# A change to a kernel

A Trainium2 kernel in raw Bass. Each change is traced through the code before it is run; then its result is given, and at the end why.

## The inputs

From the reference program:

~~~python
kernel_name = 'mk_perceiver_d2_seqx_r2_98d705'
~~~

The reference program's inputs, by name, type and shape:

~~~text
x: float32 [4, 128, 512]
ctx_1024: float32 [4, 2048, 512]
mask_1x1xSxS2_bk0: bool [1, 1, 128, 2048]
L0_xattn_Wq: float32 [512, 512]
L0_xattn_bq: float32 [512]
L0_xattn_Wk: float32 [512, 512]
L0_xattn_bk: float32 [512]
L0_xattn_Wv: float32 [512, 512]
L0_xattn_bv: float32 [512]
L0_xattn_Wo: float32 [512, 512]
L0_xattn_bo: float32 [512]
L0_attn_w_attn: float32 [512, 2056]
L0_attn_w_proj: float32 [1024, 512]
L0_attn_ln_w: float32 [64]
L0_ffn_rw1: float32 [512, 2048]
L0_ffn_rb1: float32 [2048]
L0_ffn_rw2: float32 [2048, 8]
L0_ffn_rb2: float32 [8]
L0_ffn_w1: float32 [8, 512, 2048]
L0_ffn_b1: float32 [8, 2048]
L0_ffn_w2: float32 [8, 2048, 512]
L0_ffn_b2: float32 [8, 512]
L1_xattn_Wq: float32 [512, 512]
L1_xattn_bq: float32 [512]
L1_xattn_Wk: float32 [512, 512]
L1_xattn_bk: float32 [512]
L1_xattn_Wv: float32 [512, 512]
L1_xattn_bv: float32 [512]
L1_xattn_Wo: float32 [512, 512]
L1_xattn_bo: float32 [512]
L1_xattn_gamma: float32 [512]
L1_xattn_beta: float32 [512]
L1_attn_ln_w: float32 [512]
L1_attn_ln_b: float32 [512]
L1_attn_tmk: float32 [512]
L1_attn_tmv: float32 [512]
L1_attn_tmr: float32 [512]
L1_attn_decay_w: float32 [512]
L1_attn_Wk: float32 [512, 512]
L1_attn_Wv: float32 [512, 512]
L1_attn_Wr: float32 [512, 512]
L1_attn_Wo: float32 [512, 512]
L1_ffn_router_w: float32 [512, 8]
L1_ffn_router_b: float32 [8]
L1_ffn_we_gate: float32 [8, 512, 512]
L1_ffn_we_up: float32 [8, 512, 512]
L1_ffn_we_down: float32 [8, 512, 512]
~~~

## The kernel

This version passes the check below. Parts that the changes do not touch are left out, as marked.

~~~python
from contextlib import ExitStack
import numpy as np
import concourse.bass as bass
from concourse import mybir
from concourse.alu_op_type import AluOpType as ALU
ACT = mybir.ActivationFunctionType
AX = mybir.AxisListType
F32 = mybir.dt.float32
F32R = mybir.dt.float32r
U8 = mybir.dt.uint8
U32 = mybir.dt.uint32
P = 128
D = 512
C = D // P
NB = 4
# ... lines 16 to 18 left out
HD = D // HEADS
# ... lines 20 to 23 left out
NE = 8
# ... lines 25 to 27 left out
class Mem:
    def __init__(self, nc, ctx, stage, spent):
        self.nc, self.ctx, self.stage = nc, ctx, stage
        self.sems = []
        ctx.callback(lambda: spent.extend(self.sems))
    def sb(self, name, shape, dt=F32):
        return self.ctx.enter_context(self.nc.sbuf_tensor(f"{self.stage}_{name}", shape, dt))
# ... lines 35 to 42 left out
    def __init__(self, engine, sem, turn=0, per_turn=0):
        self.engine, self.sem, self.base, self.n = engine, sem, turn * per_turn, 0
    def then(self, ins):
        self.mark(ins)
        self.engine.wait_ge(self.sem, self.base + self.n)
# ... lines 48 to 52 left out
def f32(ap):
    return ap.bitcast(F32)
def three_products(pe, out, w_hi, w_lo, m_hi, m_lo, start, stop, check=True):
    pe.matmul(out, w_hi, m_hi, start=start, stop=False, skip_group_check=not check)
    pe.matmul(out, w_hi, m_lo, start=False, stop=False, skip_group_check=not check)
    return pe.matmul(out, w_lo, m_hi, start=False, stop=stop, skip_group_check=not check)
def keep_busy(pe, k, bank, n):
    for _ in range(2 * n):
        pe.matmul(bank[:, 0:2 * P], k["warm"][:, 0:P], k["warm"][:], start=True, stop=True)
# ... lines 62 to 79 left out
def finish_rows(nc, dve, k, squared, n, twice=False):
# ... lines 81 to 109 left out
def after(engine, sem, n):
    if n > 0:
        engine.wait_ge(sem, n)
def stage_cross(nc, k, name, t, L, x, x_in, mask, norm, prefetch):
# ... lines 114 to 121 left out
    LAG = 2
# ... lines 123 to 127 left out
    with ExitStack() as ctx:
# ... lines 129 to 163 left out
        var_done, std_done, xn_done, x_turned, xT_done = (sem(s) for s in ("var", "std", "xn_done", "x_turned", "xT_done"))
# ... lines 165 to 170 left out
        a_turned, aT_done, out_made, out_read = (sem(s) for s in ("a_turned", "aT_done", "out_made", "out_read"))
        done, acc_scaled, early_scaled, early_joined, late_joined = (sem(s) for s in ("done", "acc_scaled", "early_scaled", "early_joined", "late_joined"))
        ps = k["ps"]
        S, TB, OB, KV = ps[0:4], ps[4:6], ps[6], ps[7]
        QB = (S[2], OB, TB[1], TB[0])
        YB = (KV, KV, KV, S[3])
        HALF = C * D // 2
# ... lines 178 to 184 left out
        if norm:
            gamma_row, beta_row = spare[:, 2, :], spare[:, 3, :]
            y = (spare[:, 0, :], spare[:, 1, :], spare[:, 3, :], pr[:, 0, 0, :])
            yvar, ystd, summed, squared = (sem(s) for s in ("yvar", "ystd", "summed", "squared"))
        with nc.Block() as block:
            @block.sync
            def _(sp):
                if x_in is not None:
                    for i in range(2):
                        part_of = slice(i * HALF, (i + 1) * HALF)
# ... lines 195 to 227 left out
            def _(pool):
                clear_spent(nc, k["spent"])
                def low_part(g, c):
                    pool.wait_ge(chi_done, C * g + c + 1)
                    nc.gpsimd.tensor_tensor(clo[g % 2][:, c, :], raw[:, c, :], f32(chi[g % 2][:, c, :]), ALU.subtract) \
                        .then_inc(clo_done, 1)
# ... lines 234 to 278 left out
            def _(pe):
# ... lines 280 to 294 left out
                def project_v(g, n):
# ... lines 296 to 302 left out
                    to = TB[at] if at < LAG else KV
# ... lines 304 to 323 left out
                def scores(u):
# ... lines 325 to 330 left out
                    for i, (q_part, k_part) in enumerate(((qhi, khi), (qhi, klo), (qlo, khi))):
                        for h in range(HPT):
                            rows = slice(h * HD, (h + 1) * HD)
# ... lines 334 to 454 left out
            def _(dve):
# ... lines 456 to 488 left out
                    nc.vector.tensor_scalar(manyr, k["ones"][:], many[:, 0:1], None, ALU.mult).then_inc(any_done, 1)
# ... lines 490 to 524 left out
                def keep_output(u):
# ... lines 526 to 532 left out
                    to = acc[:, b % 2, :] if i == 0 else part[:, i % 2, :]
# ... lines 534 to 545 left out
                def fold_max(g):
# ... lines 547 to 550 left out
                    new, here = low_run[:, i % 2, :], nmax[:, b % 2, i, :]
# ... lines 552 to 837 left out
        S = {}
# ... lines 839 to 844 left out
        ps, ps2 = k["ps"], k["ps2"]
# ... lines 846 to 1271 left out
def stage_experts(nc, k, name, t, x, x_out, xg, od, layer, prefetch, second):
    HT = HID // P if layer == 0 else C
    GR = HT // C
    MORE = (2 * TOK - 1) // P
    NT = NE + MORE
    NG = NT * GR
    RW = 7 if layer == 0 else 6
    PAIRS = 5
    EARLY_LANDED = 0 if layer == 0 else 2
# ... lines 1281 to 1286 stand in the diff
        stream = [(0, 0), (0, 1)]
        for g in range(2, NG):
# ... lines 1289 to 1297 left out
    place = {block: n for n, block in enumerate(stream)}
    ps_of = k["ps"]
    with ExitStack() as ctx:
# ... lines 1301 to 1311 left out
        whi = [k["home"][0]] + [m.sb(f"whi{i + 1}", [P, n, C * D], F32R) for i, n in enumerate(sizes)]
        wlo = [k["home"][1]] + [m.sb(f"wlo{i + 1}", [P, n, C * D], F32R) for i, n in enumerate(sizes)]
        def part_of(tiles, kind, g):
            if first:
                return tiles[kind][:, g % 2, :]
            at = place[kind, g] % PAIRS
            return tiles[at // 2][:, at % 2, :]
# ... lines 1319 to 1325 stand in the diff
            return (hhi if c < 2 else hlo)[:, c % 2, :]
        ob = m.sb("ob", [P, 2, D])
        mv, ve = k["mv"], k["ve"][:, 0, :]
        std, rstd = m.sb("std", [P, NB]), m.sb("rstd", [P, NB])
        if first:
            rw1 = big[:].rearrange("p (g c h) -> p g c h", g=GR, c=C)
# ... lines 1332 to 1334 left out
            router = [tile[:].rearrange("p (c h) -> p c h", c=C) for tile in k["land"]] + [rw1[:, g] for g in range(2, GR)]
            b1, b1_more = m.sb("b1", [P, NE * HT]), m.sb("b1_more", [P, MORE, HT])
            b2, weT = m.sb("b2", [NE, D]), xn[0:NE, 3, :]
            we2, we = m.sb("we2", [P, NB, 2, NE]), m.sb("we", [P, NB, NE])
        else:
            raw = own_places
        RT = HT if first else C
# ... lines 1342 to 1358 stand in the diff
        prob = m.sb("prob", [P, NB, 2])
        number, first_slot, more_slot = m.sb("number", [P, NE]), m.sb("first_slot", [P, NE]), m.sb("more_slot", [P, NE])
        full, tile_no = m.sb("full", [P, NE, 3]), m.sb("tile_no", [P, MORE, NE])
        before = m.sb("before", [P, P])
        chosen, taken, seen = m.sb("chosen", [P, NB, 2, NE]), m.sb("taken", [P, NB, NE]), m.sb("seen", [P, NB + 1, NE])
# ... lines 1364 to 1367 left out
        slot_of, slot_f, slot_i = m.sb("slot_of", [P, NB, 2, NE]), m.sb("slot_f", [P, NB, 2]), m.sb("slot_i", [P, NB * 2], U32)
        owner, owner_f, owner_i = m.sb("owner", [P, MORE, NE]), m.sb("owner_f", [P, MORE]), m.sb("owner_i", [P, MORE], U32)
# ... lines 1370 to 1376 stand in the diff
        hi_done, lo_done = [m.sem(f"hi{i}") for i in range(KINDS)], [m.sem(f"lo{i}") for i in range(KINDS)]
        x_turned, xhi_done, xlo_done = m.sem("x_turned"), m.sem("xhi"), m.sem("xlo")
        hid_made, up_made, kept, h_turned, silu_done = (m.sem(n) for n in ("hid", "up", "kept", "h_turned", "silu"))
        hhi_done, hlo_done, out_made, out_kept = (m.sem(n) for n in ("hhi", "hlo", "out_made", "out_kept"))
# ... lines 1381 to 1392 stand in the diff
                owners = {}
                def load(n):
                    kind, g = stream[n]
                    if n >= RW:
                        old_kind, old_g = stream[n - RW]
                        sp.wait_ge(lo_done[old_kind], old_g + 1)
                    i, r = g // GR, g % GR
                    src = t[names[kind]][i * GR + r] if i < NE else \
# ... lines 1401 to 1445 left out
                for i, src in enumerate(prefetch):
                    place_n = max(n for n in range(len(stream)) if n % RW == own - 2 + i)
                    kind, g = stream[place_n]
# ... lines 1449 to 1478 left out
                    nc.gpsimd.tensor_tensor(xn_lo[:, b, :], xn[:, b, :], f32(xn_hi[:, b, :]), ALU.subtract).then_inc(s_["xn_lo"], 1)
# ... lines 1480 to 1491 left out
            def _(pe):
# ... lines 1493 to 1511 left out
                def to_logits(rows, g, n):
                    if first:
                        pe.wait_ge(s_["h_read"], C * (g + 1))
                    for q in range(C):
                        if not first and q < 2:
                            pe.wait_ge(s_["xT"], q + 1)
                        elif not first:
                            pe.wait_ge(s_["xT_late"], q - 1)
# ... lines 1520 to 1540 left out
                keep_busy(pe, k, ps[4], 12 if first else 8)
                pe.wait_ge(s_["cut"], 9)
                pe.wait_ge(s_["taken"], 1)
# ... lines 1544 to 1569 stand in the diff
                    for b in range(NB):
                        last = pe.transpose(ps[7][0:NE, b * P:(b + 1) * P], we[:, b, :], k["ident"][:])
                    last.then_inc(s_["we_turned"], 1)
# ... lines 1573 to 1577 left out
                def join_late(l):
                    pe.wait_ge(out_kept, EARLY + l + 1)
                    if l == 0:
                        pe.wait_ge(s_["late_kept"], LATE)
                        pe.wait_ge(xlo_done, NT)
                        if first:
                            pe.wait_ge(s_["b_in"], 32)
                            pe.wait_ge(s_["weT"], 1)
                    for b in range(NB):
# ... lines 1587 to 1590 left out
                        if l == LATE - 1:
                            last.then_inc(s_["y_made"], 1)
                def turn_x(i):
                    for c, (a, b) in enumerate(CHUNK):
                        if i == a:
                            pe.wait_ge(xg_in[c], 16)
                    after(pe, xlo_done, i)
                    for c in range(C):
                        last = pe.transpose(XB[:, c * P:(c + 1) * P], rows_in[:, i - 1, c * P:(c + 1) * P], k["ident"][:])
# ... lines 1600 to 1618 stand in the diff
                    if first:
                        after(pe, silu_done, g - 1)
                    else:
                        after(pe, hlo_done, g)
                    to = TB[g % 2] if first else TB[0]
                    for r in range(C):
                        last = pe.transpose(to[:, r * P:(r + 1) * P], hc[:, g % 2, r * P:(r + 1) * P], k["ident"][:])
# ... lines 1626 to 1645 stand in the diff
                            after(pe, kept, g - 1)
                            expand(HB[g % 2], 0, g).then_inc(hid_made, 1)
                        if 1 <= g <= NG:
# ... lines 1649 to 1652 left out
                        if g % GR == 2 and g // GR + 1 < NT:
# ... lines 1654 to 1658 left out
                        if g == GR - 1:
                            turn_weights()
                else:
                    for g in range(NG + 1):
                        if g == 1:
                            turn_h(0)
                        if g < NG:
                            after(pe, silu_done, g)
# ... lines 1667 to 1681 stand in the diff
                            join_late(0)
                        if g >= 1:
                            contract(g - 1)
                join_late(LATE - 1)
                def first_values():
                    pe.wait_ge(k["ahead"]["lo"], 2)
# ... lines 1688 to 1695 left out
            def _(act):
                def high(kind, g):
# ... lines 1698 to 1704 left out
                    elif n >= PAIRS:
                        old_kind, old_g = stream[n - PAIRS]
                        act.wait_ge((hid_made, up_made, out_made)[old_kind], old_g + 1)
                    elif n == PAIRS - 1:
                        act.wait_ge(x_turned, 2)
                    nc.scalar.copy(part_of(whi, kind, g), raw[n % RW]).then_inc(hi_done[kind], 1)
                def high_x(i):
                    act.wait_ge(x_turned, i + 1)
                    if first:
# ... lines 1714 to 1720 stand in the diff
                    act.wait_ge(x_turned, 1 if first else 2)
                    nc.scalar.copy(late_T[:, l, :], LB[l][:]).then_inc(s_["late_kept"], 1)
                def store(i):
# ... lines 1724 to 1726 left out
                def high_rows():
                    for b in range(NB):
                        act.wait_ge(s_["xn"], b + 1)
                        nc.scalar.copy(xn_hi[:, b, :], xn[:, b, :]).then_inc(s_["xn_hi"], 1)
                def high_router(g):
# ... lines 1732 to 1736 left out
                    nc.scalar.copy(whi[1][:, g % 2, :].rearrange("p (c h) -> p c h", c=C), router[g]).then_inc(rhi_done, 1)
                if first:
                    high_router(0)
                    for c in range(C):
                        act.wait_ge(s_["turned"], c + 1)
                        nc.scalar.copy(xT_hi(c), ps[c][:]).then_inc(s_["xThi"], 1)
# ... lines 1743 to 1754 left out
                else:
                    high_rows()
                    for c in (2, 3):
                        act.wait_ge(s_["turned"], c + 1)
                        nc.scalar.copy(xT[:, c, :], ps[c][:]).then_inc(s_["xT_late"], 1)
# ... lines 1760 to 1767 left out
                def late_distances():
                    act.wait_ge(s_["low_slots"], 1)
                    for b in range(NB):
                        for i, to in enumerate((late_of, late_2nd)):
                            nc.scalar.activation(to[:, :, b * P:(b + 1) * P], in_late[:], ACT.Abs, bias=low_slot[:, b, i:i + 1]) \
                                .then_inc(s_["late_apart"], 1)
                def late_shares():
                    act.wait_ge(s_["late_apart"], 2 * NB)
                    act.wait_ge(s_["low_prob"], 1)
                    for b in range(NB):
                        for i, to in enumerate((late_of, late_2nd)):
                            nc.scalar.activation(to[:, :, b * P:(b + 1) * P], to[:, :, b * P:(b + 1) * P], ACT.Relu,
# ... lines 1780 to 1785 stand in the diff
                    for g in range(NG + 2):
                        if g < NG:
                            act.wait_ge(hid_made, g + 1)
                            after(act, h_turned, g - 1)
                            nc.scalar.copy(hc[:, g % 2, :], HB[g % 2][:]).then_inc(kept, 1)
                        if 1 <= g <= NG:
# ... lines 1792 to 1794 left out
                            if j == NE * GR:
                                act.wait_ge(s_["b1_more"], 16 * MORE)
# ... lines 1797 to 1814 left out
                    for n, i in enumerate((1, 0)):
                        act.wait_ge(hid_made, NG - 1 + n)
                        act.wait_ge(k["landed"][i], 16 * ahead_landings[i])
                        nc.scalar.copy(k["home"][0][:, n, :], k["land"][i][:]).then_inc(k["ahead"]["hi"], 1)
# ... lines 1819 to 1822 left out
                else:
                    for g in range(NG + 1):
# ... lines 1825 to 1828 left out
                        if g >= 1:
                            act.wait_ge(h_turned, g)
                            after(act, out_made, g - 2)
# ... lines 1832 to 1842 stand in the diff
                            high(2, g)
                        if g >= 1:
                            act.wait_ge(out_made, g)
                            after(act, od_done[(g - 1) % 2], 16 * ((g - 1) // 2))
# ... lines 1847 to 1853 stand in the diff
            def _(dve):
                s = Steps(dve, s_["dstep"])
                dve.wait_ge(s_["std"], 1)
                s.then(nc.vector.reciprocal(rstd[:], std[:]))
                for b in range(NB):
                    nc.vector.tensor_scalar(xn[:, b, :], x[:, b, :], mv[:, b, 0:1], rstd[:, b:b + 1],
                                            ALU.subtract, ALU.mult).then_inc(s_["xn"], 1)
# ... lines 1861 to 1867 left out
                for c in range(C):
                    if first:
                        dve.wait_ge(s_["xThi"], c + 1)
                        nc.vector.tensor_tensor(xT_lo(c), ps[c][:], f32(xT_hi(c)), ALU.subtract).then_inc(s_["xT"], 1)
# ... lines 1872 to 1874 left out
                def low(kind, g):
                    n = place[kind, g]
                    dve.wait_ge(hi_done[kind], g + 1)
                    nc.vector.tensor_tensor(part_of(wlo, kind, g), raw[n % RW], f32(part_of(whi, kind, g)), ALU.subtract).then_inc(lo_done[kind], 1)
# ... lines 1879 to 1897 left out
                nc.vector.tensor_tensor(gap[:], best[:, :, 1], best[:, :, 0], ALU.subtract).then_inc(s_["gap"], 1)
# ... lines 1899 to 1901 left out
                s.then(nc.vector.tensor_tensor(chosen[:], number[:].unsqueeze(1).unsqueeze(1).to_broadcast([P, NB, 2, NE]),
                                               bidf[:, :, 0:2].unsqueeze(3).to_broadcast([P, NB, 2, NE]), ALU.is_equal))
                nc.vector.tensor_tensor(taken[:], chosen[:, :, 0, :], chosen[:, :, 1, :], ALU.add).then_inc(s_["taken"], 1)
                dve.wait_ge(s_["taken"], 1)
                s.mark(nc.vector.tensor_copy(seen[:, 1, :], taken[:, 0, :]))
                s.mark(nc.vector.tensor_tensor(pair[:], taken[:, 2, :], taken[:, 3, :], ALU.add))
                s.then(nc.vector.tensor_tensor(seen[:, 2, :], taken[:, 0, :], taken[:, 1, :], ALU.add))
# ... lines 1909 to 1922 stand in the diff
                s.then(nc.vector.tensor_tensor_scan(extra_end[:], k["ones"][:, 0:NE], extra[:], 0.0, ALU.mult, ALU.add))
                s.then(nc.vector.tensor_tensor(extra_at[:], extra_end[:], extra[:], ALU.subtract))
                s.then(nc.vector.scalar_tensor_tensor(out=jump[:], in0=extra_at[:], scalar=float(P), in1=more_slot[:],
                                                      op0=ALU.mult, op1=ALU.add))
                s.then(nc.vector.scalar_tensor_tensor(out=slot2[:], in0=rank[:], scalar=float(P),
# ... lines 1928 to 1933 left out
                def find_owners():
                    s.then(nc.vector.tensor_tensor(owner[:], extra_end[:].unsqueeze(1).to_broadcast([P, MORE, NE]), tile_no[:], ALU.is_le))
                    s.then(nc.vector.tensor_reduce(owner_f[:], owner[:], AX.X, ALU.add))
                    nc.vector.tensor_scalar(owner_i[:], owner_f[:], float(NE - 1), None, ALU.min).then_inc(s_["owners"], 1)
                def probabilities():
                    dve.wait_ge(s_["e2"], 1)
                    s.then(nc.vector.tensor_scalar_add(e1[:], e2[:], 1.0))
                    s.then(nc.vector.reciprocal(prob[:, :, 0], e1[:]))
                    s.then(nc.vector.tensor_tensor(prob[:, :, 1], e2[:], prob[:, :, 0], ALU.mult))
                    if not first:
                        nc.vector.tensor_scalar(low_prob[:], prob[:], -1.0, None, ALU.mult).then_inc(s_["low_prob"], 1)
                def low_part(kind, c):
                    at = slice(c * D, (c + 1) * D)
                    n = place[kind, 0]
                    dve.wait_ge(hi_done[kind], 1)
                    nc.vector.tensor_tensor(part_of(wlo, kind, 0)[:, at], raw[n % RW][:, at], f32(part_of(whi, kind, 0)[:, at]), ALU.subtract) \
                        .then_inc(lo_part if c < C - 1 else lo_done[kind], 1)
                def low_first_x():
                    dve.wait_ge(x_turned, 1)
                    nc.vector.tensor_copy(xTlo[:, 0, :], XLO[0][:]).then_inc(xlo_done, 1)
                def weigh_pairs():
                    if first:
                        s.then(nc.vector.tensor_tensor(we2[:], chosen[:], prob[:].unsqueeze(3).to_broadcast([P, NB, 2, NE]), ALU.mult))
                        nc.vector.tensor_tensor(we[:], we2[:, :, 0, :], we2[:, :, 1, :], ALU.add).then_inc(s_["we"], 1)
                    s.then(nc.vector.tensor_scalar(kept_f[:], slot_f[:], float(EARLY * P), None, ALU.is_lt))
                    s.mark(nc.vector.tensor_tensor(kept_prob[:], kept_f[:], prob[:], ALU.mult))
                    s.then(nc.vector.tensor_tensor(back_f[:], kept_f[:], slot_f[:], ALU.mult))
                    nc.vector.tensor_copy(back_i[:], back_f[:].rearrange("p b k -> p (b k)")).then_inc(s_["probs"], 1)
                def keep_weights():
                    if first:
                        dve.wait_ge(s_["we_turned"], 1)
                        dve.wait_ge(s_["scattered"], 16 * 2 * NB)
# ... lines 1966 to 1974 stand in the diff
                    last.then_inc(xlo_done, 1)
                def keep_out(i):
                    dve.wait_ge(out_made, GR * (i + 1))
                    after(dve, od_done[i % 2], 16 * (i // 2))
                    nc.vector.tensor_copy(ob[:, i % 2, :], OB[i % 2][:]).then_inc(out_kept, 1)
                def low_ahead():
                    for n, i in enumerate((1, 0)):
                        dve.wait_ge(hid_made, NG - 1 + n)
                        dve.wait_ge(k["ahead"]["hi"], n + 1)
                        nc.vector.tensor_tensor(k["home"][1][:, n, :], k["land"][i][:], f32(k["home"][0][:, n, :]), ALU.subtract) \
                            .then_inc(k["ahead"]["lo"], 1)
# ... lines 1986 to 1996 left out
                def add_late():
                    if not first:
                        dve.wait_ge(s_["late_near"], 2 * NB)
                    for l in range(LATE):
                        nc.vector.tensor_tensor(late_of[:, l, :], late_of[:, l, :], late_2nd[:, l, :], ALU.add).then_inc(s_["late_made"], 1)
                if first:
                    probabilities()
                    low_first_x()
                    late_by_comparison()
                    add_late()
                    find_owners()
                    weigh_pairs()
# ... lines 2009 to 2023 stand in the diff
                            keep_weights()
                        if 1 <= g <= NG:
                            j = g - 1
                            dve.wait_ge(silu_done, j + 1)
                            after(dve, out_made, j - 1)
                            nc.vector.tensor_copy(hhi[:, j % 2, :], act_h[:, j % 2, :]).then_inc(hhi_done, 1)
                            dve.wait_ge(hhi_done, j + 1)
                            nc.vector.tensor_tensor(hlo[:, j % 2, :], act_h[:, j % 2, :], f32(hhi[:, j % 2, :]), ALU.subtract) \
                                .then_inc(hlo_done, 1)
# ... lines 2033 to 2042 left out
                        if g >= 2 and (g - 2) % GR == GR - 1:
                            keep_out((g - 2) // GR)
                else:
                    for g in range(NG + 1):
                        if g >= 1:
# ... lines 2048 to 2070 stand in the diff
                    if not first:
                        add_back(b)
                    dve.wait_ge(s_["y_made"], b + 1)
# ... lines 2074 to 2079 left out
def stage_rwkv(nc, k, t, x, x_out, prefetch):
    KINDS = 3
    with ExitStack() as ctx:
# ... lines 2083 to 2087 left out
        hi, lo = ([m.sb(f"{n}{i}", [P, C, NB, P], F32R) for i in range(KINDS)] for n in ("hi", "lo"))
# ... lines 2089 to 2091 left out
        whi, wlo = ([tile[:, i, :].rearrange("p (c n) -> p c n", c=C) for i in range(2)]
                    + [m.sb(f"{n}{i}", [P, C, D], F32R)[:] for i in range(2, KINDS + 1)] for n, tile in zip(("whi", "wlo"), k["home"]))
# ... lines 2094 to 2103 left out
        s_ = {n: m.sem(n) for n in ("c_in", "dstep", "std", "zn", "turned", "zT", "decay", "rise", "blend", "hi", "lo",
                                    "whi", "wlo", "v_made", "vT", "k_made", "kv", "state", "shi", "slo", "r_made", "r", "o_made",
                                    "rate", "done", "stored", "grown", "xz", "summed", "squared")}
        w_in = [m.sem(f"w_in{i}") for i in range(KINDS + 1)]
        ps = k["ps"]
# ... lines 2109 to 2224 left out
                    nc.vector.tensor_tensor(wlo[i][:], raw[i % 2], f32(whi[i][:]), ALU.subtract).then_inc(s_["wlo"], 1)
# ... lines 2226 to 2232 left out
                    nc.vector.tensor_tensor(lo[i][:, c], blend[:, c % 2], f32(hi[i][:, c]), ALU.subtract).then_inc(s_["lo"], 1)
# ... lines 2234 to 2280 left out
def build(nc, t, out, stages=99):
    def dram(name, shape, dt=F32):
        return nc.dram_tensor(name, shape, dt, kind="Internal").ap()
    slots = (NE + (2 * TOK - 1) // P) * P
    xg, od = dram("slot_rows", (slots, D)), dram("slot_outputs", (slots, D))
    with ExitStack() as ctx:
        k = {
            "ident": ctx.enter_context(nc.sbuf_tensor("ident", [P, P], F32)),
            "ones": ctx.enter_context(nc.sbuf_tensor("ones", [P, P], F32)),
            "warm": ctx.enter_context(nc.sbuf_tensor("warm", [P, 2 * P], F32R)),
            "stats": ctx.enter_context(nc.sbuf_tensor("row_stats", [P, NB, 6], F32)),
            "mv": ctx.enter_context(nc.sbuf_tensor("row_mv", [P, NB, 2], F32)),
            "ve": ctx.enter_context(nc.sbuf_tensor("row_ve", [P, 2, NB], F32)),
            "low_mean": ctx.enter_context(nc.sbuf_tensor("low_mean", [P, NB], F32)),
            "row_var": ctx.enter_context(nc.sbuf_tensor("row_var", [P, NB], F32)),
            "home": [ctx.enter_context(nc.sbuf_tensor(n, [P, 2, C * D], F32R)) for n in ("home_hi", "home_lo")],
            "land": [ctx.enter_context(nc.sbuf_tensor(f"land{i}", [P, C * D], F32)) for i in range(2)],
            "landed": [nc.alloc_semaphore(f"landed{i}") for i in range(2)],
            "landings": [0, 0],
            "ahead": {n: nc.alloc_semaphore(f"ahead_{n}") for n in ("hi", "lo", "v")},
            "spent": [],
# ... lines 2302 to 2310 stand in the diff
            nxt = (t["L1_attn_Wv"],) if layer == 1 else (t["L0_attn_w_attn"][:, :, 0:D], t["L0_attn_w_attn"][:, :, D:2 * D])
            stage_cross(nc, k, f"c{layer}", t, f"L{layer}_xattn_", rows, x_in, mask, layer == 1, nxt)
# ... lines 2313 to 2380 left out
~~~

## The check

Each version is built for the chip and then run in the instruction-level simulator with its race detector on. The run must end, and the outputs must be finite and agree with the reference within bounds. A version can fail by a data race, a semaphore race, a deadlock, NaN or inf, wrong values, a read of memory that it has not written, or a refusal by the build. The simulator fills memory that was never written with NaN and refuses most reads of bytes that still belong to an earlier tile.

## Change 1, to the kernel above

~~~diff
--- before.py
+++ after.py
@@ -1281,6 +1281,7 @@
     first = layer == 0
     LATE = 2
     EARLY = NT - LATE
+    PICKED = 1 if layer == 0 else 3
     names = ("L0_ffn_w1", "L0_ffn_w2") if first else ("L1_ffn_we_gate", "L1_ffn_we_up", "L1_ffn_we_down")
     KINDS = len(names)
     if first:
@@ -1319,7 +1320,8 @@
         xn, xT = m.sb("xn", [P, NB, D]), m.sb("xT", [P, C, TOK])
         xThi, xTlo = m.sb("xThi", [P, 2, C * P], F32R), m.sb("xTlo", [P, 2, C * P], F32R)
         hc, act_h = xT[:, 0:2, :], xT[:, 2:4, :]
-        hhi, hlo = m.sb("hhi", [P, 2, C * P], F32R), m.sb("hlo", [P, 2, C * P], F32R)
+        h4 = m.sb("h4", [P, 4, C * P], F32R)
+        hhi, hlo = h4[:, 0:2, :], h4[:, 2:4, :]
         def xT_hi(c):
             return (xThi if c < 2 else xTlo)[:, c % 2, :]
         def xT_lo(c):
@@ -1342,17 +1344,18 @@
         rw2, rw2_wide = m.sb("rw2", [P, RT, NE]), ob[:, 1, 0:RT * HD].rearrange("p (j e) -> p j e", j=RT)
         rb2, fold = m.sb("rb2", [P, NE]), m.sb("fold", [P, NE])
         part = ob[:, 0, :]
-        here = hlo[:, 0, :].rearrange("p (b t) -> p b t", b=NB)
+        here = hlo[:, 0, :].rearrange("p (b t) -> p b t", b=NB) if first else \
+            h4[:].rearrange("p i n -> p (i n)")[:, 0:NB * PICKED * P].rearrange("p (b t) -> p b t", b=NB)
+        picked = k["ps4"][:].rearrange("p (c n) -> p c n", c=C)
         xn_hi, xn_lo = (tile[KINDS - 1][:, 1 if first else 0, :].rearrange("p (b d) -> p b d", b=NB) for tile in (whi, wlo))
         XLO = (ps_of[4], ps_of[5])
-        here_next = hlo[:, 1, :].rearrange("p (b t) -> p b t", b=NB)
         late_of, late_2nd = rows_in[:, 9:9 + LATE, :], rows_in[:, 9 + LATE:9 + 2 * LATE, :]
         late_T = xn[:, 0:LATE, :]
         in_tile, in_late = m.sb("in_tile", [P, P]), m.sb("in_late", [P, LATE, P])
         kept_f, back_f, back_i = m.sb("kept_f", [P, NB, 2]), m.sb("back_f", [P, NB, 2]), m.sb("back_i", [P, NB * 2], U32)
         kept_prob = m.sb("kept_prob", [P, NB, 2])
         table, lo_part = m.sb("table", [P, 1]), m.sem("lo_part")
-        low_slot, turn, low_prob = (m.sb(n, [P, NB, 2]) for n in ("low_slot", "turn", "low_prob"))
+        low_slot, low_prob, turn = m.sb("low_slot", [P, NB, 2]), m.sb("low_prob", [P, NB, 2]), m.sb("turn", [P, NB, 3])
         logit, rank = m.sb("logit", [P, NB, NE]), m.sb("rank", [P, NB, NE])
         best, bidx, bidf = m.sb("best", [P, NB, 8]), m.sb("bidx", [P, NB, 8], U32), m.sb("bidf", [P, NB, 8])
         gap, e2, e1 = m.sb("gap", [P, NB]), m.sb("e2", [P, NB]), m.sb("e1", [P, NB])
@@ -1370,7 +1373,7 @@
         raw_in = [m.sem(f"raw{i}") for i in range(RW)]
         s_ = {n: m.sem(n) for n in ("rw_in", "b_in", "wide", "folds", "xThi", "here", "late_made", "probs", "late_turned", "late_kept", "dstep", "std", "xn", "turned", "xT", "h_made", "h_read", "logits_made",
                                     "logits_kept", "logits", "gap", "e2", "filled", "cut", "taken", "seen", "ranked", "slots", "owners", "scattered",
-                                    "we", "we_turned", "weT", "y_made", "y_added", "b1_more", "out", "stored", "summed", "squared", "low_slots", "next", "late_apart", "low_prob", "late_near", "xn_hi", "xn_lo", "xT_late")}
+                                    "we", "we_turned", "weT", "y_made", "y_added", "b1_more", "out", "stored", "summed", "squared", "low_slots", "late_apart", "low_prob", "late_near", "xn_hi", "xn_lo", "xT_late")}
         xg_in = [m.sem(f"xg{i}") for i in range(4)]
         r1_in = [m.sem(f"r1_in{i}") for i in range(GR)]
         rhi_done, rlo_done = m.sem("rhi"), m.sem("rlo")
@@ -1381,12 +1384,13 @@
         od_done = [m.sem(f"od{i}") for i in range(2)]
         back_in = [m.sem(f"back{i}") for i in range(NB)]
         RWN = 48 if first else 32
-        CHUNK = ((1, 3), (3, 7), (7, 11), (11, NT)) if first else ((2, 4), (4, 7), (7, 11), (11, NT))
+        CHUNK = ((1, 3), (3, 7), (7, 11), (11, NT)) if first else ((3, 4), (4, 7), (7, 11), (11, NT))
         ps = k["ps"]
         HB, TB, OB, XB = ps[0:2], ps[2:4], ps[4:6], ps[6]
         LB = (ps[7], ps[5] if first else ps[3])
         GB, UB = ps[0], ps[1]
         JB = (ps[0], ps[1], ps[6], ps[7])
+        CB = ps[5] if first else ps[2]
         with nc.Block() as block:
             @block.sync
             def _(sp):
@@ -1544,26 +1548,26 @@
                 pe.matmul(ps[6][:, 0:NB * NE], before[:], taken[:].rearrange("p b e -> p (b e)"), start=True, stop=False)
                 pe.wait_ge(s_["seen"], 2)
                 pe.matmul(ps[6][:, 0:NB * NE], k["ones"][:], seen[:, 0:NB, :].rearrange("p b e -> p (b e)"), start=False, stop=True)
-                pe.matmul(ps[5][:, 0:NE], k["ones"][:], seen[:, NB, :], start=True, stop=True).then_inc(s_["ranked"], 1)
-                keep_busy(pe, k, ps[4], 2)
-                def place(i, taker, b):
-                    for to, rows in ((XB, xn_hi), (XLO[i], xn_lo)):
-                        for c in range(C):
-                            last = pe.matmul(to[:, c * P:(c + 1) * P], rows[:, b, c * P:(c + 1) * P], taker[:, b, :],
-                                             start=(b == 0 and c == 0), stop=(b == NB - 1), skip_group_check=True)
-                    return last
+                pe.matmul(CB[:, 0:NE], k["ones"][:], seen[:, NB, :], start=True, stop=True).then_inc(s_["ranked"], 1)
+                keep_busy(pe, k, ps[4] if first else ps[3], 4)
                 def place_first():
                     for b in range(NB):
                         pe.wait_ge(s_["here"], b + 1)
                         pe.wait_ge(s_["xn_lo"], b + 1)
-                        last = place(0, here, b)
+                        for to, rows in ((XB, xn_hi), (XLO[0], xn_lo)):
+                            for c in range(C):
+                                last = pe.matmul(to[:, c * P:(c + 1) * P], rows[:, b, c * P:(c + 1) * P], here[:, b, :],
+                                                 start=(b == 0 and c == 0), stop=(b == NB - 1), skip_group_check=True)
                     last.then_inc(x_turned, 1)
-                def place_next():
-                    pe.wait_ge(xhi_done, 1)
+                def place_three():
                     for b in range(NB):
-                        pe.wait_ge(s_["next"], b + 1)
-                        last = place(1, here_next, b)
-                    last.then_inc(x_turned, 1)
+                        pe.wait_ge(s_["here"], PICKED * (b + 1))
+                        pe.wait_ge(s_["xn_lo"], b + 1)
+                        for c in range(C):
+                            for n, rows in enumerate((xn_hi, xn_lo)):
+                                last = pe.matmul(picked[:, c, 0:PICKED * P], rows[:, b, c * P:(c + 1) * P], here[:, b, :],
+                                                 start=(b == 0 and n == 0), stop=(b == NB - 1 and n == 1), skip_group_check=True)
+                    last.then_inc(x_turned, PICKED)
                 def turn_weights():
                     pe.wait_ge(s_["we"], 1)
                     pe.wait_ge(s_["late_kept"], LATE)
@@ -1600,19 +1604,28 @@
                     last.then_inc(x_turned, 1)
                 def expand(bank, kind, g):
                     i = g // GR
-                    if first or g > 0:
+                    hi, lo = part_of(whi, kind, g), part_of(wlo, kind, g)
+                    if first:
                         pe.wait_ge(lo_done[kind], g + 1)
+                        pe.wait_ge(xhi_done, i + 1)
+                        pe.wait_ge(xlo_done, i + 1)
+                        for c in range(C):
+                            last = three_products(pe, bank[:], xThi[:, i % 2, c * P:(c + 1) * P], xTlo[:, i % 2, c * P:(c + 1) * P],
+                                                  hi[:, c * D:(c + 1) * D], lo[:, c * D:(c + 1) * D], c == 0, c == C - 1)
+                        return last
+                    pe.wait_ge(hi_done[kind], g + 1)
                     pe.wait_ge(xhi_done, i + 1)
+                    for c in range(C):
+                        pe.matmul(bank[:], xThi[:, i % 2, c * P:(c + 1) * P], hi[:, c * D:(c + 1) * D], start=(c == 0), stop=False)
                     pe.wait_ge(xlo_done, i + 1)
                     for c in range(C):
-                        if not first and g == 0:
-                            if c < C - 1:
-                                pe.wait_ge(lo_part, kind * (C - 1) + c + 1)
-                            else:
-                                pe.wait_ge(lo_done[kind], 1)
-                        last = three_products(pe, bank[:], xThi[:, i % 2, c * P:(c + 1) * P], xTlo[:, i % 2, c * P:(c + 1) * P],
-                                              part_of(whi, kind, g)[:, c * D:(c + 1) * D], part_of(wlo, kind, g)[:, c * D:(c + 1) * D],
-                                              c == 0, c == C - 1)
+                        pe.matmul(bank[:], xTlo[:, i % 2, c * P:(c + 1) * P], hi[:, c * D:(c + 1) * D], start=False, stop=False)
+                    for c in range(C):
+                        if g == 0 and c < C - 1:
+                            pe.wait_ge(lo_part, kind * (C - 1) + c + 1)
+                        elif g == 0 or c == 0:
+                            pe.wait_ge(lo_done[kind], g + 1)
+                        last = pe.matmul(bank[:], xThi[:, i % 2, c * P:(c + 1) * P], lo[:, c * D:(c + 1) * D], start=False, stop=(c == C - 1))
                     return last
                 def turn_h(g):
                     pe.wait_ge(kept, g + 1)
@@ -1626,20 +1639,38 @@
                     last.then_inc(h_turned, 1)
                 def contract(g):
                     i, j = g // GR, g % GR
-                    pe.wait_ge(lo_done[KINDS - 1], g + 1)
-                    pe.wait_ge(hlo_done, g + 1)
+                    hi, lo = part_of(whi, KINDS - 1, g), part_of(wlo, KINDS - 1, g)
                     if j == 0:
                         after(pe, out_kept, i - 1)
                         if first and i == 1:
                             pe.wait_ge(s_["late_kept"], LATE)
+                    if first:
+                        pe.wait_ge(lo_done[KINDS - 1], g + 1)
+                        pe.wait_ge(hlo_done, g + 1)
+                        for r in range(C):
+                            last = three_products(pe, OB[i % 2][:], hhi[:, g % 2, r * P:(r + 1) * P], hlo[:, g % 2, r * P:(r + 1) * P],
+                                                  hi[:, r * D:(r + 1) * D], lo[:, r * D:(r + 1) * D],
+                                                  j == 0 and r == 0, j == GR - 1 and r == C - 1)
+                        last.then_inc(out_made, 1)
+                        return
+                    if g == 0:
+                        pe.wait_ge(xlo_done, PICKED)
+                    pe.wait_ge(hi_done[KINDS - 1], g + 1)
+                    pe.wait_ge(hhi_done, g + 1)
                     for r in range(C):
-                        last = three_products(pe, OB[i % 2][:], hhi[:, g % 2, r * P:(r + 1) * P], hlo[:, g % 2, r * P:(r + 1) * P],
-                                              part_of(whi, KINDS - 1, g)[:, r * D:(r + 1) * D],
-                                              part_of(wlo, KINDS - 1, g)[:, r * D:(r + 1) * D],
-                                              j == 0 and r == 0, j == GR - 1 and r == C - 1)
+                        pe.matmul(OB[g % 2][:], hhi[:, g % 2, r * P:(r + 1) * P], hi[:, r * D:(r + 1) * D], start=(r == 0), stop=False)
+                    pe.wait_ge(hlo_done, g + 1)
+                    for r in range(C):
+                        pe.matmul(OB[g % 2][:], hlo[:, g % 2, r * P:(r + 1) * P], hi[:, r * D:(r + 1) * D], start=False, stop=False)
+                    pe.wait_ge(lo_done[KINDS - 1], g + 1)
+                    for r in range(C):
+                        last = pe.matmul(OB[g % 2][:], hhi[:, g % 2, r * P:(r + 1) * P], lo[:, r * D:(r + 1) * D], start=False, stop=(r == C - 1))
                     last.then_inc(out_made, 1)
-                place_first()
-                keep_busy(pe, k, ps[2], 2)
+                if first:
+                    place_first()
+                else:
+                    place_three()
+                keep_busy(pe, k, ps[2] if first else ps[3], 3)
                 if first:
                     for g in range(NG + 2):
                         if g < NG:
@@ -1667,15 +1698,12 @@
                             expand(GB, 0, g).then_inc(hid_made, 1)
                         if g >= 2:
                             turn_h(g - 1)
-                        if 1 <= g < NT - 1:
+                        if PICKED <= g + 1 < NT:
                             turn_x(g + 1)
                         if g < NG:
                             after(pe, kept, g)
                             expand(UB, 1, g).then_inc(up_made, 1)
-                        if g == 0:
-                            place_next()
-                            keep_busy(pe, k, ps[7], 2)
-                        if g == 2:
+                        if g == 3:
                             for l in range(LATE):
                                 turn_late(l)
                         if g == NG:
@@ -1714,7 +1742,10 @@
                         after(act, hid_made, GR * (i - 1))
                     else:
                         after(act, up_made, i - 1)
-                    nc.scalar.copy(xThi[:, i % 2, :], XB[:]).then_inc(xhi_done, 1)
+                    if first or i >= PICKED:
+                        nc.scalar.copy(xThi[:, i % 2, :], XB[:]).then_inc(xhi_done, 1)
+                    else:
+                        nc.scalar.copy(xThi[:, i % 2, :].rearrange("p (c t) -> p c t", c=C), picked[:, :, i * P:(i + 1) * P]).then_inc(xhi_done, 1)
                 def keep_late(l):
                     act.wait_ge(s_["late_turned"], l + 1)
                     act.wait_ge(s_["scattered"], 16 * 2 * NB)
@@ -1780,6 +1811,7 @@
                                                  bias=prob[:, b, i:i + 1], scale=low_prob[:, b, i:i + 1]).then_inc(s_["late_near"], 1)
                 high_x(0)
                 if not first:
+                    high_x(1)
                     late_distances()
                 if first:
                     act.wait_ge(s_["b_in"], 32)
@@ -1832,11 +1864,11 @@
                             nc.scalar.copy(hhi[:, (g - 1) % 2, :], TB[0][:]).then_inc(hhi_done, 1)
                         if 0 < g < NG - 1:
                             high(0, g + 1)
-                        if 1 <= g < NT - 1:
+                        if PICKED <= g + 1 < NT:
                             high_x(g + 1)
                         if g == 0:
                             late_shares()
-                            high_x(1)
+                            high_x(2)
                         if 0 < g < NG - 1:
                             high(1, g + 1)
                         if g < NG:
@@ -1847,7 +1879,7 @@
                             nc.scalar.copy(ob[:, (g - 1) % 2, :], OB[(g - 1) % 2][:]).then_inc(out_kept, 1)
                         if 1 <= g <= EARLY:
                             store(g - 1)
-                        if g == 2:
+                        if g == 3:
                             for l in range(LATE):
                                 keep_late(l)
             @block.vector
@@ -1909,14 +1941,16 @@
                 nc.vector.tensor_tensor(seen[:, 3, :], seen[:, 2, :], taken[:, 2, :], ALU.add).then_inc(s_["seen"], 1)
                 nc.vector.tensor_tensor(seen[:, 4, :], seen[:, 2, :], pair[:], ALU.add).then_inc(s_["seen"], 1)
                 dve.wait_ge(s_["ranked"], 1)
-                count = ps[5][:, 0:NE]
-                def pick(to, e, made):
+                count = CB[:, 0:NE]
+                def pick():
                     for b in range(NB):
-                        nc.vector.tensor_scalar(to[:, b, :], in_tile[:], turn[:, b, e:e + 1], -1.0, ALU.subtract, ALU.is_equal).then_inc(made, 1)
+                        for e in range(PICKED):
+                            nc.vector.tensor_scalar(here[:, b, e * P:(e + 1) * P], in_tile[:], turn[:, b, e:e + 1], -1.0,
+                                                    ALU.subtract, ALU.is_equal).then_inc(s_["here"], 1)
                 s.then(nc.vector.tensor_copy(rank[:], ps[6][:, 0:NB * NE].rearrange("p (b e) -> p b e", b=NB)))
-                s.then(nc.vector.scalar_tensor_tensor(out=turn[:], in0=rank[:, :, 0:2], scalar=1.0, in1=taken[:, :, 0:2],
+                s.then(nc.vector.scalar_tensor_tensor(out=turn[:], in0=rank[:, :, 0:3], scalar=1.0, in1=taken[:, :, 0:3],
                                                       op0=ALU.add, op1=ALU.mult))
-                pick(here, 0, s_["here"])
+                pick()
                 s.mark(nc.vector.tensor_tensor(slot[:], rank[:], first_slot[:].unsqueeze(1).to_broadcast([P, NB, NE]), ALU.add))
                 s.then(nc.vector.tensor_tensor(over[:], count.unsqueeze(2).to_broadcast([P, NE, 3]), full[:], ALU.is_gt))
                 s.then(nc.vector.tensor_reduce(extra[:], over[:], AX.X, ALU.add))
@@ -1966,9 +2000,10 @@
                         dve.wait_ge(x_turned, 1)
                         nc.vector.tensor_copy(weT, ps[7][0:NE, :]).then_inc(s_["weT"], 1)
                 def low_x(i):
-                    if i < (1 if first else 2):
-                        dve.wait_ge(x_turned, i + 1)
-                        last = nc.vector.tensor_copy(xTlo[:, i % 2, :], XLO[i][:])
+                    if not first and i < PICKED:
+                        dve.wait_ge(xhi_done, i + 1)
+                        last = nc.vector.tensor_tensor(xTlo[:, i % 2, :].rearrange("p (c t) -> p c t", c=C), picked[:, :, i * P:(i + 1) * P],
+                                                       f32(xThi[:, i % 2, :]).rearrange("p (c t) -> p c t", c=C), ALU.subtract)
                     else:
                         dve.wait_ge(xhi_done, i + 1)
                         last = nc.vector.tensor_tensor(xTlo[:, i % 2, :], XB[:], f32(xThi[:, i % 2, :]), ALU.subtract)
@@ -2009,15 +2044,14 @@
                     low(1, 0)
                 else:
                     nc.vector.tensor_scalar(low_slot[:], slot_f[:], -1.0, None, ALU.mult).then_inc(s_["low_slots"], 1)
-                    low_part(0, 0)
-                    low_part(0, 1)
-                    low_first_x()
-                    low_part(0, 2)
-                    low_part(0, 3)
+                    for c in range(C - 1):
+                        low_part(0, c)
+                    low_x(0)
+                    probabilities()
+                    low_part(0, C - 1)
                     for c in range(C):
                         low_part(1, c)
-                    probabilities()
-                    pick(here_next, 1, s_["next"])
+                    low_x(1)
                 if first:
                     for g in range(NG + 2):
                         if g == GR + 1:
@@ -2048,23 +2082,24 @@
                             dve.wait_ge(hhi_done, g)
                             nc.vector.tensor_tensor(hlo[:, (g - 1) % 2, :], TB[0][:], f32(hhi[:, (g - 1) % 2, :]), ALU.subtract) \
                                 .then_inc(hlo_done, 1)
-                        if g == 1:
+                        if g == 2:
                             add_late()
+                            find_owners()
+                        if g == 3:
+                            weigh_pairs()
                         if g + 1 < NG:
                             low(0, g + 1)
-                        if 1 <= g < NT - 1:
+                        if PICKED <= g + 1 < NT:
                             low_x(g + 1)
                         if g < NG:
                             dve.wait_ge(up_made, g + 1)
                             dve.wait_ge(silu_done, g + 1)
                             after(dve, h_turned, g - 1)
                             nc.vector.tensor_tensor(hc[:, g % 2, :], act_h[:, g % 2, :], UB[:], ALU.mult).then_inc(kept, 1)
-                        if g == 0:
-                            find_owners()
-                            weigh_pairs()
-                            low_x(1)
                         if g + 1 < NG:
                             low(1, g + 1)
+                        if g == 0:
+                            low_x(2)
                         if g < NG:
                             low(2, g)
                 for b in range(NB):
@@ -2302,9 +2337,9 @@
             "root": ctx.enter_context(nc.sbuf_tensor("root", [P, 1], F32)),
         }
         k["ps2"] = [ctx.enter_context(nc.psum_tensor(f"wide{i}", [P, 2 * 512], F32)) for i in range(2)]
-        one = [ctx.enter_context(nc.psum_tensor(f"bank{i}", [P, 512], F32)) for i in range(4, 8)]
+        k["ps4"] = ctx.enter_context(nc.psum_tensor("bank", [P, 4 * 512], F32))
         k["ps"] = [k["ps2"][0][:, 0:512], k["ps2"][0][:, 512:1024], k["ps2"][1][:, 0:512], k["ps2"][1][:, 512:1024]] \
-            + [x[:, :] for x in one]
+            + [k["ps4"][:, i * 512:(i + 1) * 512] for i in range(4)]
         stage_constants(nc, k)
         rows = ctx.enter_context(nc.sbuf_tensor("rows", [P, NB, D], F32))
         def cross(layer, x_in, mask):
~~~

### Trace

1. Hunks in order.
- `PICKED` is 1 for layer 0 and 3 for layer 1.
- `hhi`, `hlo` become halves of one tile `h4` [P, 4, 512], with the same total size.
- Layer 1 `here` is the first 1536 elements of `h4`. `picked` views `ps4` as [P, 4, 512]. `here_next` is removed and `turn` grows to [P, NB, 3].
- Semaphore `next` is removed.
- Layer 1 `CHUNK` starts at (3, 4). `CB` is ps[5] or ps[2].
- The count matmul goes to `CB`, `keep_busy` to ps[3] in layer 1. `place_three` replaces `place_next` and adds 3 to `x_turned` once.
- `expand` and `contract` in layer 1 run as three passes with separate waits. `contract(0)` waits `xlo_done >= 3`.
- PE loop: `turn_x` starts from tile 3, `turn_late` moves to g == 3.
- ACT: `high_x` reads `picked` for i < 3. `high_x(1)` moves before the loop, `high_x(2)` runs at g == 0, `keep_late` at g == 3.
- DVE: `pick` writes three blocks per b. `low_x` subtracts from `picked`. The order of `low_x`, `probabilities`, `add_late`, `find_owners` and `weigh_pairs` changes.
- `build`: banks 4 to 7 become one tensor `ps4`.

2. Constants for layer 1. NB = 4 gives 512 tokens, so MORE = 1023 // 128 = 7 and NT = 15. HT = C gives GR = 1 and NG = 15. `picked[:, c, :]` is bank 4 + c, so `picked` shares banks with OB (4, 5), XB (6) and LB[0] (7).

3. Is the `place_three` matmul legal, and does it accumulate rightly? The output is 384 fp32 columns in one bank. At b = 0 and n = 0 each bank c gets its own `start=True`. The other 7 matmuls per bank add. Each bank holds one group, so no start clears another group's bits. `here[:, b, :]` is 384 columns, written by three `tensor_scalar` calls; the wait `here >= 3(b+1)` takes the values 3, 6, 9, 12. Operands remain F32R in SBUF. This closes.

4. Does `place_three` overwrite bank 6 while the rank is still read? DVE copies `rank` from ps[6] under `s.then`, then `pick()` increments `here`, and PE waits on `here`. That orders bank 6. The count is read later by `over`, which is why it moved to ps[2], outside `picked`. The next printed write to ps[2] is `turn_h(0)`, behind `kept >= 1`, which DVE gives long after `over`. Earlier readers of ps[2] and ps[3] are the ACT `xT_late` copies, which `to_logits` waits for at q = 2 and 3.

5. Is `here` overwritten while PE reads it? It covers `hhi[0]`, `hhi[1]` and `hlo[0]`. ACT writes `hhi[0]` after `h_turned >= 1`, a PE increment later than `place_three`. The Trainium skill, "PSUM — Partial Sum Buffer", states that matmuls start and complete in program order, so the reads are finished.

6. Writes to `xThi` and `xTlo`. Tile i uses slot i % 2.
- `high_x(0)` and `high_x(1)` wait `x_turned >= 1` and `>= 2`, both met by the jump to 3.
- `high_x(2)` writes slot 0 after `up_made >= 1`, so both expands of tile 0 are done. It must also follow `low_x(0)`, which reads `xThi[0]`; `expand(GB, 0, 0)` waits `xlo_done >= 1` before its second pass, so that chain holds.
- `low_x(2)` writes `xTlo[0]` after `xhi_done >= 3`, which follows `up_made >= 1`.
- `xlo_done` counts 1, 2, 3 from `low_x(0..2)`, then 4 from `low_x(3)` at g = 2. `low_first_x` is no longer called in layer 1, so the total stays at NT = 15.

7. Later PE writes into banks 4 to 7. `contract(0)` writes bank 4 after `xlo_done >= 3`, which follows `high_x(2)` and `low_x(2)`. `turn_x(3)` at g = 2 waits `after(pe, xlo_done, 3)`. `turn_late` at g = 3 comes later on PE. All of these close. `x_turned` runs 3, then 4 from `turn_x(3)`, and `high_x(3)` waits 4. The last trip, g = 13, turns tile 14 and reaches 15.

8. Do ACT and DVE read the same bank at once? Each access `picked[:, :, i*128:(i+1)*128]` touches all four banks on all 128 partitions. ACT runs:
`high_x(0)`: wait `x_turned >= 1`, copy, `xhi_done` = 1.
`high_x(1)`: wait `x_turned >= 2`, `after(act, up_made, 0)` is no wait, copy columns 128 to 255.
DVE runs `low_x(0)`: `dve.wait_ge(xhi_done, 1)`, then reads columns 0 to 127 of banks 4 to 7.
The wait orders `low_x(0)` after `high_x(0)` only. `high_x(1)` waits on nothing from DVE, and `low_x(0)` does not wait for `xhi_done >= 2`. The three `low_part(0, c)` calls before it wait `hi_done[0] >= 1`; the call `high(0, 0)` is in left-out lines. The PE gate `after(pe, silu_done, g)` and ACT's printed order give no route from `high_x(1)` to `low_x(0)`. If DVE already waits at `xhi_done`, both reads begin when `high_x(0)` completes. The same skill page states that a ScalarE read and a VectorE read on one bank and quadrant collide, also at disjoint columns. In the old code ACT read XB (bank 6) and DVE read XLO (banks 4, 5), which kept the engines apart. This pair is unordered.

9. Is there a second such pair? `high_x(2)` waits `up_made >= 1`. `low_x(1)` precedes the DVE loop and follows `low_part(1, 3)`. `up_made` = 1 needs `lo_done[1] >= 1` from `low_part(1, 3)`, but not `xlo_done >= 2`: `expand(UB, 1, 0)` waits `xlo_done >= 1`. So `low_x(1)` reading columns 128 to 255 is unordered with `high_x(2)` reading columns 256 to 383 of the same banks. `low_x(1)` would mostly finish during the last matmul pass, yet no semaphore says so.

10. Deadlock check. `late_shares` at ACT g = 0 needs `low_prob`, given by `probabilities()` after `low_x(0)`, which needs only `high_x(0)`. `low_x(2)` at DVE g = 0 needs `high_x(2)`, which needs `up_made >= 1`; that needs `low_part(1, ·)`, already issued. `low(1, 1)` waits `hi_done[1] >= 2`, from left-out ACT lines. `expand(GB, 0, 1)` needs `xlo_done >= 2` and `low(0, 1)`, both earlier than `low_x(2)`. `find_owners` now comes at g = 2; the SP wait on `owners` is left out. `add_late` at DVE g = 2 precedes `turn_late` at PE g = 3. No cycle is visible.

11. The split `expand` and `contract`. The waits cover `hi_done` before pass one, `xlo_done` or `hlo_done` before pass two, and `lo_part` or `lo_done` before pass three. For kind 1 at g = 0 the `lo_part` values are 4, 5, 6, and DVE issues all three parts of kind 0 first. The three products are unchanged. In layer 0 only `keep_busy` counts and the width of `turn` change.

12. Weighing. All write-against-read hazards on `picked`, `h4` and `CB` close. Left open are the read-against-read pairs of steps 8 and 9, ACT against DVE on banks 4 to 7 with no ordering in the printed lines. Doubt remains because the bytes are disjoint, both accesses are reads, and the position of `high(0, 0)` is left out. The forecast is a PSUM bank conflict between `high_x(1)` and `low_x(0)` in layer 1, met before any other fault.

Verdict before the run: it fails with a data race (chance of passing: 40 in 100).

### Result

The version failed with a data race.

~~~text
PsumBankConflict: PSUM bank conflict (core 0): DVE READ(bank) and the earlier Activation READ(bank) both use PSUM bank 4, partitions 0-31, and nothing orders them: the earlier instruction is Activation instruction #2017 and engine DVE is only synchronized with Activation instructions through #2016.
Prior Instruction I-26166 : ACT TensorCopy wait:S[moe1_x_turned]>=2 out=[dt.float32r@moe1_xThi_set+512:[[1024, 128], [1, 512]]] in=[dt.float32@bank_set+128:[[2048, 128], [512, 4], [1, 128]]]  update:S[moe1_xhi]++1
Current Instruction I-26600 : DVE TensorTensor wait:S[moe1_xhi]>=1 out=[dt.float32r@moe1_xTlo_set:[[1024, 128], [1, 512]]] in=[dt.float32@bank_set:[[2048, 128], [512, 4], [1, 128]], dt.float32@moe1_xThi_set:[[1024, 128], [1, 512]]] op=AluOpType.subtract  update:S[moe1_xlo]++1
~~~

## Trying a fix

Step 8 found this fault: ACT #2017, `high_x(1)` with `x_turned>=2`, and DVE `low_x(0)` with `xhi>=1` read bank 4 unordered. `low_x(0)` must wait for `xhi_done >= 2`. Step 9's sibling pair needs `high_x(2)` to wait for `xlo_done >= 2`.

~~~diff
--- before.py
+++ after.py
@@ -1746,4 +1746,6 @@
                         nc.scalar.copy(xThi[:, i % 2, :], XB[:]).then_inc(xhi_done, 1)
                     else:
+                        if i == PICKED - 1:
+                            act.wait_ge(xlo_done, i)
                         nc.scalar.copy(xThi[:, i % 2, :].rearrange("p (c t) -> p c t", c=C), picked[:, :, i * P:(i + 1) * P]).then_inc(xhi_done, 1)
                 def keep_late(l):
@@ -2002,5 +2004,5 @@
                 def low_x(i):
                     if not first and i < PICKED:
-                        dve.wait_ge(xhi_done, i + 1)
+                        dve.wait_ge(xhi_done, max(i + 1, PICKED - 1))
                         last = nc.vector.tensor_tensor(xTlo[:, i % 2, :].rearrange("p (c t) -> p c t", c=C), picked[:, :, i * P:(i + 1) * P],
                                                        f32(xThi[:, i % 2, :]).rearrange("p (c t) -> p c t", c=C), ALU.subtract)
~~~

The reads of `picked` become a chain: `high_x(0)`, `high_x(1)`, `low_x(0)`, `low_x(1)`, `high_x(2)`, `low_x(2)`. No count changes. The first new wait needs only `x_turned`; the second needs `low_x(1)`, which directly follows the `low_part(1, 3)` that `up_made >= 1` already needs, so no cycle appears. `contract(0)` and `turn_x(3)` still wait for three `xlo_done`. The risk left is a second fault in left-out lines, such as the moved `find_owners` or the `CHUNK` loads, so passing is likely but not certain. Chance of passing: 77 in 100.

The patched version passed the check.

The run confirms that the patched order passes; it was not run on a chip. This cures the fault: `low_x(0)` now follows `high_x(1)`, giving up their overlap, which was the collision. "`low_x(0)` must wait for `xhi_done >= 2`" is too strong: `high_x(1)` could wait for `xlo_done >= 1` instead. The wait in `high_x(2)` closes the step 9 pair by the code, but no run tested it alone. "Needs `high_x(2)` to wait for `xlo_done >= 2`" is too strong as well: the same wait in `expand(UB, 1, 0)` would order the pair through `up_made >= 1`.

## Why change 1 failed

The deciding rule is in the Trainium skill, "PSUM — Partial Sum Buffer": two engines on one bank and quadrant collide, reads against reads and disjoint columns included; colliding readers mostly get wrong data and the run ends with status 1004. A chip would be harmed whenever the two reads overlap (not run). Before the change ACT read XB (bank 6) while DVE read XLO (banks 4, 5) for these tiles.

The trace in hindsight. The forecast was right, and step 8 decided it. One sentence is false, without effect on the forecast: step 11 says that in layer 0 only the `keep_busy` counts and the width of `turn` change, but there too `hhi` and `hlo` become halves of `h4`, banks 4 to 7 become views of `ps4`, and `contract` waits on `lo_done` and `hlo_done` after `out_kept` instead of before it. The result settles the doubt of step 12: two reads of disjoint columns count as a conflict, and the left-out `high(0, 0)` gives no ordering. The pair of step 9 is not reported; the patched version orders it by `xlo_done >= 2` in `high_x(2)`. Step 10 rested on left-out lines (`high(1, 1)`, the wait on `owners`), and step 4 on the left-out call of `to_logits`, whose waits on `xT_late` are printed.

To carry over. When a change packs several tiles into shared PSUM banks that both ScalarE and VectorE read, list each ACT read against each DVE read by bank and quadrant, not by column, and find a semaphore for every pair, including ACT's read of tile i + 1 against DVE's read of tile i.
